# A change to a kernel

A Trainium2 kernel in raw Bass. Each change is traced through the code before it is run; then its result is given, and at the end why.

## The inputs

The reference program's inputs, by name, type and shape:

~~~text
L0_attn_X: float32 [2, 1024, 128]
L0_attn_W_qkv: float32 [128, 3072]
L0_attn_W_out: float32 [1024, 128]
L0_ffn_norm_weight: float32 [128]
L0_ffn_router_w: float32 [8, 128]
L0_ffn_sw1: float32 [128, 512]
L0_ffn_sb1: float32 [512]
L0_ffn_sw2: float32 [512, 128]
L0_ffn_sb2: float32 [128]
L0_ffn_ew1: float32 [8, 128, 512]
L0_ffn_eb1: float32 [8, 512]
L0_ffn_ew2: float32 [8, 512, 128]
L0_ffn_eb2: float32 [8, 128]
L1_attn_Wq: float32 [2048, 128]
L1_attn_Wk: float32 [2048, 128]
L1_attn_Wv: float32 [2048, 128]
L1_attn_Wo: float32 [128, 2048]
L1_attn_lambda_q1: float32 [8, 128]
L1_attn_lambda_k1: float32 [8, 128]
L1_attn_lambda_q2: float32 [8, 128]
L1_attn_lambda_k2: float32 [8, 128]
L1_attn_rms_scale: float32 [256]
L1_ffn_w1_w: float32 [512, 128]
L1_ffn_w1_s: float32 [512]
L1_ffn_w2_w: float32 [512, 128]
L1_ffn_w2_s: float32 [512]
L1_ffn_h1_w: float32 [512, 512]
L1_ffn_h1_s: float32 [512]
L1_ffn_h2_w: float32 [512, 512]
L1_ffn_h2_s: float32 [512]
L1_ffn_w3_w: float32 [128, 512]
L1_ffn_w3_s: float32 [128]
~~~

## The kernel

This version passes the check below. Parts that the changes do not touch are left out, as marked.

~~~python
import math
from contextlib import ExitStack
import concourse.bass as bass
from concourse import mybir
F32 = mybir.dt.float32
F32R = mybir.dt.float32r
ALU = mybir.AluOpType
ACT = mybir.ActivationFunctionType
AX = mybir.AxisListType
P = 128
EPS_LN = 1e-5
EPS_RMS0 = 1e-8
# ... lines 13 to 15 left out
BANK = 512
def sandwich_kernel(nc, t, out):
    B, SEQ, D = t["x"].shape
    TOK = B * SEQ
    NT = TOK // P
    NC = TOK // BANK
    TPC = BANK // P
    KT = SEQ // P
    H0, DH0 = t["l0_wv"].shape[0], 64
# ... lines 25 to 28 left out
    HID = t["ffn0_w1"].shape[2]
    HT = HID // P
    SLOTS = B * KT
    assert D == P and B == 2 and KT == 8 and SEQ == 2 * BANK and HT == 4
    ctx = ExitStack()
    with ctx:
        def sem(name):
            return ctx.enter_context(nc.semaphore(name))
        def sb_in(scope):
            used = [0]
            def buffer(name, shape, dt=F32):
                if name is None:
# ... lines 41 to 49 left out
                return scope.enter_context(nc.sbuf_tensor(name, shape, dt))
            return buffer
        pads = []
        KB = 1024
        LOW = 94 * KB
        A0_END = 129 * KB
        ps_s = ctx.enter_context(nc.psum_tensor("ps_s", [P, 2, 2, BANK], F32))
        ps_t = ctx.enter_context(nc.psum_tensor("ps_t", [P, 2, BANK], F32))
        ps_o = ctx.enter_context(nc.psum_tensor("ps_o", [P, BANK], F32))
        ps_m = ctx.enter_context(nc.psum_tensor("ps_m", [P, BANK], F32))
        sb = sb_in(ctx)
        X = sb("X", [P, NT, D])
        ident = sb("ident", [P, P])
        xT_hi = sb("xT_hi", [P, TOK], F32R)
        xT_lo = sb("xT_lo", [P, TOK], F32R)
        stats = sb("stats", [P, 4, TPC, 6])
        mv = sb("mv", [P, 4, TPC, 2])
        rstd = sb("rstd", [P, 4, TPC])
        xhat = sb("xhat", [P, TPC, D])
        xst = [sb(f"xst{i}", [P, TPC, D]) for i in range(2)]
        ones = sb("ones", [P, P])
        minus_half = sb("minus_half", [P, TPC])
        Y = sb("Y", [P, NT, D])
        Yflat = Y[:, :, :].rearrange("p t d -> p (t d)")
# ... lines 74 to 82 stand in the diff
        a0_kh = [sb(f"a0_kh{b}", [P, SEQ], F32R) for b in range(B)]
        a0_kl = [sb(f"a0_kl{b}", [P, SEQ], F32R) for b in range(B)]
        a0_v = [sb(f"a0_v{b}", [P, KT, 2 * DH0], F32R) for b in range(B)]
        a0_p = [sb(f"a0_p{i}", [P, SEQ]) for i in range(4)]
        a0_pth = [sb(f"a0_pth{i}", [P, KT, BANK], F32R) for i in range(2)]
        a0_ptl = [sb(f"a0_ptl{i}", [P, KT, BANK], F32R) for i in range(2)]
        a0_o = [sb(f"a0_o{i}", [P, BANK]) for i in range(2)]
        a0_negmax = sb("a0_negmax", [P, 4])
        a0_sum = sb("a0_sum", [P, 4])
        a0_rsum = sb("a0_rsum", [P, 4])
        sb(None, A0_END)
        scope.close()
        scope = ExitStack()
        sb = sb_in(scope)
        f0_w1_hi = sb("f0_w1_hi", [P, NE, HID], F32R)
        f0_w1_lo = sb("f0_w1_lo", [P, NE, HID], F32R)
        f0_w2 = sb("f0_w2", [P, NE, HT, D])
        f0_b1 = sb("f0_b1", [P, NE, HT])
        f0_b2 = sb("f0_b2", [NE, D])
        f0_nw = sb("f0_nw", [P, 1])
        f0_rw = sb("f0_rw", [P, NR])
        f0_nT = [sb(f"f0_nT{i}", [P, BANK]) for i in range(2)]
        f0_h = [[sb(f"f0_h{i}{j}", [P, BANK]) for j in range(HT)] for i in range(2)]
        f0_rank = sb("f0_rank", [P, NR])
# ... lines 107 to 121 left out
        sb = sb_in(scope)
# ... lines 123 to 152 left out
        a1_r = sb("a1_r", [P, 2])
        scope.close()
        scope = ExitStack()
        sb = sb_in(scope)
        f1_a = [sb(f"f1_a{i}", [P, BANK]) for i in range(2)]
        f1_f = [sb(f"f1_f{i}", [P, BANK]) for i in range(4)]
        f1_hi = [[[sb(f"f1_hi{i}{k}{j}", [P, BANK], F32R) for j in range(HT)] for k in range(2)] for i in range(2)]
        f1_lo = [[[sb(f"f1_lo{i}{k}{j}", [P, BANK], F32R) for j in range(HT)] for k in range(2)] for i in range(2)]
        f1_y = [sb(f"f1_y{i}", [P, BANK]) for i in range(2)]
        sb(None, LOW)
        f1_raw = sb("f1_raw", [P, 2 * HID + 2 * HT * HID + HT * D])
        f1_w = sb("f1_w", [P, 2 * HID + 2 * HT * HID + HT * D], F32R)
        f1_s = sb("f1_s", [P, 4 * HT + 1])
        assert (2 * f1_w.shape[1] + f1_s.shape[1]) <= 6 * WC + 8 * SEQ
        scope.close()
        f1_w12 = f1_w[:, 0:2 * HID].rearrange("p (w n) -> p w n", w=2)
        f1_wh = f1_w[:, 2 * HID:2 * HID + 2 * HT * HID].rearrange("p (w k n) -> p w k n", w=2, k=HT)
        f1_w3 = f1_w[:, 2 * HID + 2 * HT * HID:].rearrange("p (k n) -> p k n", k=HT)
        x_dram = t["x"].rearrange("b (t p) d -> p (b t) d", p=P)
        out_dram = out.rearrange("b (t p) d -> p (b t) d", p=P)
        S = {name: ctx.enter_context(nc.semaphore(name)) for name in (
            "pool_step", "norm_var", "norm_rstd", "waited", "x_lo", "x_turned", "x_hi", "ident_ready", "xst_ready",
            "y_zero", "y0_turned", "x1_ready", "dve_step", "out_stored", "x_final",
# ... lines 176 to 181 stand in the diff
            "a1_split_in", "a1_split_hi", "a1_split_lo", "a1_exped", "a1_scores", "a1_combined", "a1_pt_lo",
            "a1_turned", "a1_o_normed", "a1_pv", "a1_added", "a1_ot_in", "a1_ot_out", "a1_out_in",
            "a1_lprod_ready", "a1_lsum_in", "a1_w_lo", "a1_lexped", "a1_wo_scaled", "a1_pt_hi", "a1_negmaxed",
            "a1_squared", "a1_lam_loaded", "a1_rsummed", "a1_c_ready", "a1_rms_ready", "a1_w_hi",
            "a1_wo_loaded", "a1_rms_loaded", "a1_rms_eps",
            "f1_loaded", "f1_w_ready", "f1_gelued", "f1_pre", "f1_split", "f1_hidden", "f1_y_out", "f1_down",
            "f1_y_used", "f1_y_turned", "f1_s_loaded", "f1_gated", "f1_silued", "f1_hi_ready",
        )}
        S["x_loaded"] = [ctx.enter_context(nc.semaphore(f"x_loaded{i}")) for i in range(NC)]
        S["f0_w1_loaded"] = [ctx.enter_context(nc.semaphore(f"f0_w1_loaded{i}")) for i in range(NE)]
        S["a1_w_loaded"] = [ctx.enter_context(nc.semaphore(f"a1_w_loaded{i}")) for i in range(B)]
        def from0(count):
            return max(count, 0) if isinstance(count, int) else count
        def row(ap, h):
            if isinstance(h, int):
                return ap[h]
            return ap[bass.ds(h, 1)].rearrange("a p n -> (a p) n")
        def heads(eng, count, body):
            body(0, True, False)
            with eng.Fori(1, count - 1) as h:
                body(h, False, False)
            body(count - 1, False, True)
        class Count:
# ... lines 205 to 231 left out
        def norm_apply(dve, n, par, src, dst):
            dve.wait_ge(S["norm_rstd"], n + 1)
            for i in range(TPC):
                ins = dve.tensor_scalar(dst(i), src(i), mv[:, par, i, 0:1], rstd[:, par, i:i + 1],
                                        ALU.subtract, ALU.mult)
# ... lines 237 to 246 left out
        def norm_rstd_rms(pool, n, par):
            pool.wait_ge(S["norm_var"], n + 1)
            pool.sem_inc(S["waited"], 1)
            pool.tensor_scalar(rstd[:, par, :], mv[:, par, :, 1], 1 + EPS_RMS0, EPS_LN * EPS_RMS0, ALU.mult, ALU.add)\
# ... lines 251 to 267 left out
        def norm_pair(dve, stage, n, c, src):
            for i in range(2):
# ... lines 270 to 275 left out
                elif stage == 1:
                    norm_apply(dve, n + i, par, from_tile, staged).then_inc(S["dve_step"], 1)
                    dve_steps.next()
                elif stage == 2:
# ... lines 280 to 284 left out
                elif stage == 3:
# ... lines 286 to 300 left out
        def turn_act(act, k, c, scale=1.0):
            act.wait_ge(S["x_turned"], k + 1)
            act.activation(xT_hi[:, c * BANK:(c + 1) * BANK], ps_t[:, c % 2, :], ACT.Copy, scale=scale)\
                .then_inc(S["x_hi"], 1)
        def turn_dve(dve, k, c, src):
            dve.wait_ge(S["x_hi"], k + 1)
            cols = slice(c * BANK, (c + 1) * BANK)
            dve.tensor_tensor(xT_lo[:, cols], src, xT_hi[:, cols], ALU.subtract).then_inc(S["x_lo"], 1)
# ... lines 309 to 313 left out
        def input_act(act):
            for c in range(NC):
                act.wait_ge(S["x_turned"], c + 1)
                act.activation(xT_f[:, c * BANK:(c + 1) * BANK], ps_t[:, c % 2, :], ACT.Copy)
# ... lines 318 to 321 left out
            for c in range(NC):
                dve.wait_ge(S["x_loaded"][c], 16)
                x_tile = lambda i: tile(X, c * TPC + i)
                norm_stats(dve, NORM_IN + c, c % 2, x_tile)
                dve.wait_ge(S["x_turned"], from0(c - 1))
                norm_apply(dve, NORM_IN + c, c % 2, x_tile, lambda i: tile(xst[c % 2], i))\
                    .then_inc(S["xst_ready"], 1)
                if c:
                    turn_dve(dve, TURN_IN + c - 1, c - 1, ps_t[:, (c - 1) % 2, :])
            turn_dve(dve, TURN_IN + NC - 1, NC - 1, ps_t[:, (NC - 1) % 2, :])
        def input_pool(pool):
            pool.memset(minus_half[:, :], -0.5).then_inc(S["pool_step"], 1)
            pool.wait_ge(S["pool_step"], pool_steps.next())
            pool.sem_inc(S["waited"], 1)
            pool.memset(ident[:, :], 0.0).then_inc(S["ident_ready"], 1)
            pool.wait_ge(S["ident_ready"], 1)
            pool.affine_select(out=ident[:, :], in_=ident[:, :], compare_op=ALU.not_equal, fill=1.0, base=0,
                               pattern=[[-1, P]], channel_multiplier=1).then_inc(S["ident_ready"], 1)
            for c in range(NC):
                norm_rstd(pool, NORM_IN + c, c % 2)
        def input_sp(sp):
            for c in range(NC):
                sp.dma_start(X[:, c * TPC:(c + 1) * TPC, :], x_dram[:, c * TPC:(c + 1) * TPC, :])\
                    .then_inc(S["x_loaded"][c], 16)
# ... lines 346 to 366 stand in the diff
                z -= 1
            if (z >= 0 and A0_PIECES[z][0] == "out") or (z < 0 and not first):
                pe.wait_ge(S["a0_out_added"], a0_outs(h, z))
            else:
                pe.wait_ge(S["a0_split_lo"], a0_splits(h, z, last))
        def first_bank(i):
            return ps_s[:, i % 4 // 2, i % 2, :]
        def a0_pe_split(pe, piece, ps_m=ps_m):
            kind, b, half = piece
            if kind == "v":
                for j in range(TPC):
# ... lines 378 to 388 stand in the diff
            pe.matmul(ps_m[:, :], a0_wo[:, :], a0_o[par][:, :], start=True, stop=True).then_inc(S["a0_out_in"], 1)
        def a0_pe_turn(pe, g, q):
            pe.wait_ge(S["a0_p_normed"], g + 1)
            for half in range(2):
                pe.wait_ge(S["a0_pt_lo"], from0(2 * g + (half - 1)))
                for j in range(4):
                    k0 = (half * 4 + j) * P
                    ins = pe.transpose(ps_t[:, half, j * P:(j + 1) * P], a0_p[q % 4][:, k0:k0 + P], ident[:, :])
                ins.then_inc(S["a0_turned"], 1)
        def a0_pe_pv(pe, n, of_head, quarter):
            if quarter == 0:
                pe.wait_ge(S["a0_pt_lo"], 8 * n + 8)
                pe.wait_ge(S["a0_o_out"], n)
            b, par = of_head // 2, of_head % 2
            for kt in range(2 * quarter, 2 * quarter + 2):
                pe.matmul(ps_o[:, :], a0_v[b][:, kt, :], a0_pth[par][:, kt, :], start=kt == 0, stop=False)
                ins = pe.matmul(ps_o[:, :], a0_v[b][:, kt, :], a0_ptl[par][:, kt, :], start=False, stop=kt == KT - 1)
            if quarter == 3:
                ins.then_inc(S["a0_pv"], 1)
        def a0_pe(pe):
            pe.wait_ge(S["x_lo"], NC)
            pe.wait_ge(S["a0_w_lo"], 1)
            for i, s in enumerate(A0_NEXT):
                a0_pe_split(pe, A0_PIECES[s], first_bank(i))
            pe.wait_ge(S["a0_wv_loaded"], 16)
            def body(h, first, last):
                for s in range(SLOTS):
# ... lines 416 to 422 stand in the diff
                        queries = a0_q[b][:, q * P:(q + 1) * P]
                        pe.matmul(ps_s[:, s % 2, half, :], queries, a0_kh[b][:, k], start=True, stop=False)
                        ins = pe.matmul(ps_s[:, s % 2, half, :], queries, a0_kl[b][:, k], start=False, stop=True)
                    ins.then_inc(S["a0_scores"], 1)
                    piece = a0_piece(s, first, last)
                    if piece is not None:
                        a0_bank_free(pe, h, s, first, last)
                        if piece[0] == "out":
                            if s == 11:
# ... lines 432 to 438 stand in the diff
                            a0_pe_split(pe, piece)
                    if not (first and s < 2):
                        a0_pe_turn(pe, g - 2, (s - 2) % SLOTS)
                    n, quarter = (s - 6) // 4, (s - 6) % 4
                    if not (first and n < 0):
                        if s in (6, 14):
                            pe.wait_ge(S["a0_split_lo"], a0_splits(h, s - 1, last))
                        a0_pe_pv(pe, h * 4 + n, n % 4, quarter)
            heads(pe, H0, body)
            g, n = H0 * SLOTS, H0 * 4
            for i in range(2):
                a0_pe_turn(pe, g - 2 + i, SLOTS - 2 + i)
                a0_pe_pv(pe, n - 2, 2, 2 + i)
            pe.wait_ge(S["a0_exped"], g)
            for c in range(2):
                y0_turn(pe, c)
            for quarter in range(4):
                a0_pe_pv(pe, n - 1, 3, quarter)
                if quarter == 1:
                    pe.wait_ge(S["a0_out_added"], n - 2)
                    a0_pe_out(pe, n - 2, 0)
            pe.wait_ge(S["a0_out_added"], n - 1)
            a0_pe_out(pe, n - 1, 1)
        def a0_act_split(act, count, piece, ps_m=ps_m):
            kind, b, half = piece
            cols = slice(half * BANK, (half + 1) * BANK)
            act.wait_ge(S["a0_split_in"], count)
# ... lines 466 to 475 stand in the diff
            cols = slice(half * BANK, (half + 1) * BANK)
            dve.wait_ge(S["a0_split_hi"], count)
            if kind == "v":
# ... lines 479 to 490 stand in the diff
        def a0_act(act):
            for i, s in enumerate(A0_NEXT):
                a0_act_split(act, i + 1, A0_PIECES[s], first_bank(i))
            def pt_hi(g, q):
                for half in range(2):
                    act.wait_ge(S["a0_turned"], 2 * g + (half + 1))
                    act.activation(a0_pth[(q // 4) % 2][a0_pt_part(q, half)],
                                   ps_t[:, half, :].rearrange("p (t c) -> p t c", c=P), ACT.Copy)\
                        .then_inc(S["a0_pt_hi"], 1)
            def o_out(n, par):
                act.wait_ge(S["a0_pv"], n + 1)
                act.wait_ge(S["a0_out_in"], from0(n - 1))
                act.activation(a0_o[par][:, :], ps_o[:, :], ACT.Copy).then_inc(S["a0_o_out"], 1)
            def body(h, first, last):
                for s in range(SLOTS):
                    g = h * SLOTS + s
                    if s % 4 == 2 and not (first and s < 10):
                        o_out(h * 4 + (s - 10) // 4, (s - 10) // 4 % 2)
                    piece = a0_piece(s, first, last)
                    if piece is not None and piece[0] != "out":
                        a0_act_split(act, a0_splits(h, s, last), piece)
                    if not (first and s < 2):
                        q = (s - 2) % SLOTS
# ... lines 514 to 526 left out
        def a0_dve(dve):
            for i, s in enumerate(A0_NEXT):
                a0_dve_split(dve, i + 1, A0_PIECES[s], first_bank(i))
            def pt_lo(g, q):
                for half in range(2):
                    dve.wait_ge(S["a0_pt_hi"], 2 * g + (half + 1))
                    at = a0_pt_part(q, half)
                    dve.tensor_tensor(a0_ptl[(q // 4) % 2][at], ps_t[:, half, :].rearrange("p (t c) -> p t c", c=P),
                                      a0_pth[(q // 4) % 2][at], ALU.subtract).then_inc(S["a0_pt_lo"], 1)
            def add_out(n, of_head):
                dve.wait_ge(S["a0_out_in"], n + 1)
                dve.wait_ge(S["a0_out_added"], n)
                y = Yflat[:, of_head * BANK:(of_head + 1) * BANK]
                dve.tensor_tensor(y, ps_m[:, :], y, ALU.add).then_inc(S["a0_out_added"], 1)
            def rsum(g, s):
                col = slice(s % 4, s % 4 + 1)
# ... lines 543 to 545 left out
            def body(h, first, last):
                for s in range(SLOTS):
# ... lines 548 to 553 left out
                    piece = a0_piece(s, first, last)
                    if piece is not None and piece[0] == "out":
                        add_out(h * 4 + piece[1], piece[1] % 4)
                    elif piece is not None:
                        a0_dve_split(dve, a0_splits(h, s, last), piece)
# ... lines 559 to 563 left out
            pt_lo(g - 2, SLOTS - 2)
            pt_lo(g - 1, SLOTS - 1)
            dve.wait_ge(S["y0_turned"], 2)
            y0_norm(dve, 0, 0)
            add_out(n - 2, 2)
            y0_norm(dve, 1, 0)
            y0_norm(dve, 2, 0)
            add_out(n - 1, 3)
        def a0_pool(pool):
            def weights(h):
                pool.wait_ge(S["a0_wqk_loaded"], h * 16 + 16)
                pool.sem_inc(S["waited"], 1)
                pool.tensor_scalar(a0_wqk_hi[:, :], a0_wqk_raw[:, :], 1.0, 0.0, ALU.mult, ALU.add)\
                    .then_inc(S["a0_w_hi"], 1)
                pool.wait_ge(S["a0_w_hi"], h + 1)
                pool.tensor_tensor(a0_wqk_lo[:, :], a0_wqk_raw[:, :], a0_wqk_hi[:, :], ALU.subtract)\
                    .then_inc(S["a0_w_lo"], 1)
            weights(0)
            def scale(g, s):
                pool.wait_ge(S["a0_rsummed"], g + 1)
                pool.sem_inc(S["waited"], 1)
                pool.tensor_scalar(a0_p[s % 4][:, :], a0_p[s % 4][:, :], a0_rsum[:, s % 4:s % 4 + 1], 1.0,
                                   ALU.mult, ALU.mult).then_inc(S["a0_p_normed"], 1)
            def body(h, first, last):
# ... lines 588 to 594 stand in the diff
            heads(pool, H0, body)
            scale(H0 * SLOTS - 1, SLOTS - 1)
        def a0_load_first(sp):
            sp.dma_start(a0_wqk_raw[:, :], t["l0_wqk"][0]).then_inc(S["a0_wqk_loaded"], 16)
            sp.dma_start(a0_wv[:, :], t["l0_wv"][0]).then_inc(S["a0_wv_loaded"], 16)
# ... lines 600 to 614 stand in the diff
            return ps_s[:, c // 2, c % 2, :]
        def y0_turn(pe, c):
            pe.wait_ge(S["a0_out_added"], 4 * (H0 - 1) + c + 1)
            for i in range(TPC):
                ins = pe.transpose(y0_bank(c)[:, i * P:(i + 1) * P], Yflat[:, (c * TPC + i) * P:(c * TPC + i + 1) * P],
                                   ident[:, :])
            ins.then_inc(S["y0_turned"], 1)
        def y0_norm(dve, stage, pair):
            norm_pair(dve, stage, NORM_A0 + 4 * pair, 2 * pair, lambda i, k: bank_tile(y0_bank(2 * pair + i), k))
        def f0_pre_pe(pe):
            y0_turn(pe, 2)
            y0_turn(pe, 3)
            for c in range(NC):
                pe.wait_ge(S["xst_ready"], NC + c + 1)
                turn_pe(pe, TURN_A0 + c, c, lambda i: xst[c % 2][:, i, :])
                if c:
                    logits_pe(pe, c - 1)
            logits_pe(pe, NC - 1)
            pe.wait_ge(S["f0_comb_ready"], 1)
            for i in range(NT):
                ins = pe.transpose(ps_s[0:NE, i // 8, i // 4 % 2, (i % 4) * P:(i % 4 + 1) * P], f0_comb[:, i, :],
                                   ident[:, :])
            ins.then_inc(S["f0_combT_in"], 1)
            pe.wait_ge(S["f0_combT_ready"], 1)
# ... lines 639 to 643 left out
        def logits_pe(pe, c):
            pe.wait_ge(S["f0_nT_ready"], c + 1)
            for i in range(TPC):
                k = (c * TPC + i) * NR
                ins = pe.matmul(ps_m[:, k:k + NR], f0_nT[c % 2][:, i * P:(i + 1) * P], f0_rw[:, :], start=True, stop=True)
            ins.then_inc(S["f0_logits"], 1)
        def f0_pre_act(act):
            act.wait_ge(S["a0_out_added"], 4 * H0)
            act.wait_ge(S["f0_small_loaded"], 16 * 4)
            def w1_hi(e):
                act.wait_ge(S["f0_w1_loaded"][e], 16)
                act.activation(f0_w1_hi[:, e, :], f0_w1_raw[:, e, :], ACT.Copy).then_inc(S["f0_w1_hi_ready"], 1)
            for c in range(NC):
# ... lines 657 to 661 left out
                act.activation(f0_nT[c % 2][:, :], ps_t[:, c % 2, :], ACT.Copy, scale=f0_nw[:, 0:1])\
                    .then_inc(S["f0_nT_ready"], 1)
                turn_act(act, TURN_A0 + c, c, scale=f0_nw[:, 0:1])
            act.wait_ge(S["f0_logits"], NC)
            act.activation(f0_prob[:, :, :], ps_m[:, 0:NT * NR].rearrange("p (t e) -> p t e", e=NR), ACT.Exp,
                           scale=-1.0).then_inc(S["f0_exped"], 1)
            w1_hi(NE - 1)
            act.wait_ge(S["f0_combT_in"], 1)
            act.activation(f0_combT[:, :], ps_s[0:NE, :, :, :], ACT.Copy).then_inc(S["f0_combT_ready"], 1)
            act.wait_ge(S["f0_bias_in"], 1)
            act.activation(Y[:, :, :], ps_s[:, :, :, :], ACT.Copy).then_inc(S["f0_y_started"], 1)
        def f0_pre_dve(dve):
# ... lines 674 to 699 left out
            for k, p in ((0, f0_prob), (1, f0_left)):
                step(dve.tensor_reduce(f0_top[k][:, :], p[:, :, :], AX.X, ALU.max))
                step(dve.tensor_tensor(f0_tmp[:, :, :], p[:, :, :], over_e(f0_top[k]), ALU.is_equal))
                step(dve.tensor_tensor(f0_tmp2[:, :, :], f0_tmp[:, :, :], rank, ALU.mult))
                step(dve.tensor_reduce(f0_idx[:, :], f0_tmp2[:, :, :], AX.X, ALU.max))
                step(dve.tensor_tensor(f0_one[k][:, :, :], f0_tmp2[:, :, :], over_e(f0_idx), ALU.is_equal))
                if k == 0:
                    step(dve.scalar_tensor_tensor(out=f0_left[:, :, :], in0=f0_one[0][:, :, :], scalar=-4.0,
                                                  in1=f0_prob[:, :, :], op0=ALU.mult, op1=ALU.add))
# ... lines 709 to 711 left out
            for k in range(2):
                step(dve.tensor_tensor(f0_top[k][:, :], f0_top[k][:, :], f0_idx[:, :], ALU.mult))
                step(dve.tensor_tensor(f0_one[k][:, :, :], f0_one[k][:, :, :], over_e(f0_top[k]), ALU.mult))
# ... lines 715 to 717 left out
        def f0_pre_pool(pool):
# ... lines 719 to 723 left out
            for e in range(NE):
                pool.wait_ge(S["f0_w1_hi_ready"], e + 1)
                pool.tensor_tensor(f0_w1_lo[:, e, :], f0_w1_raw[:, e, :], f0_w1_hi[:, e, :], ALU.subtract)\
# ... lines 727 to 733 left out
        def f0_pe(pe):
# ... lines 735 to 737 left out
            with pe.Fori(0, NC) as c:
                x = bass.ds(c * BANK, BANK)
                def up(e):
                    pe.wait_ge(S["f0_w1_lo_ready"], e + 1)
                    for ht in range(HT):
# ... lines 743 to 747 left out
                        w = slice(ht * P, (ht + 1) * P)
                        pe.matmul(bank, f0_w1_hi[:, e, w], xT_hi[:, x], start=True, stop=False)
                        pe.matmul(bank, f0_w1_hi[:, e, w], xT_lo[:, x], start=False, stop=False)
                        pe.matmul(bank, f0_w1_lo[:, e, w], xT_hi[:, x], start=False, stop=True)\
# ... lines 752 to 774 left out
        def f0_dve(dve):
            dve.wait_ge(S["f0_y_started"], 1)
            with dve.Fori(0, NC) as c:
                dve_steps.enter(c, 4)
                for e in range(NE):
                    dve.wait_ge(S["f0_down"], c * NE + (e + 1))
                    dve.wait_ge(S["f0_added"], c * NE + e)
                    for i in range(TPC):
                        y = Y[:, bass.ds(c * TPC + i, 1), :]
                        w = f0_comb[:, bass.ds(c * TPC + i, 1), e:e + 1].rearrange("p a b -> p (a b)")
                        ins = dve.scalar_tensor_tensor(out=y, in0=bank_tile(ps_t[:, e % 2, :], i), scalar=w, in1=y,
                                                       op0=ALU.mult, op1=ALU.add)
# ... lines 787 to 801 left out
        A1_FIRST = [piece for slot in HALF_BODY for piece in slot]
        NP1 = len(A1_FIRST)
        def a1_pieces(s, last):
            if last and s >= KT:
                return []
            return [(kind, 1 if s < KT else 0, half) for kind, half in HALF_BODY[s % KT]]
        def a1_splits(h, s, last, of_slot=99):
            n = sum(len(a1_pieces(z, last)) for z in range(s)) + min(of_slot, len(a1_pieces(s, last)) if s >= 0 else 0)
            return h * (2 * NP1) + (NP1 + n)
        def a1_pe_piece(pe, piece, ps_m=ps_m):
            kind, b, half = piece
            if kind == V:
                w = slice(4 * DH1, 4 * DH1 + DV1)
                for j in range(2):
                    k0 = b * SEQ + (half * 2 + j) * P
                    dst = ps_m[:, j * DV1:(j + 1) * DV1]
                    pe.matmul(dst, xT_hi[:, k0:k0 + P], a1_w_hi[b][:, w], start=True, stop=False)
                    pe.matmul(dst, xT_hi[:, k0:k0 + P], a1_w_lo[b][:, w], start=False, stop=False)
                    ins = pe.matmul(dst, xT_lo[:, k0:k0 + P], a1_w_hi[b][:, w], start=False, stop=True)
            else:
                w = slice(kind * DH1, (kind + 1) * DH1)
                x = slice(b * SEQ + half * BANK, b * SEQ + (half + 1) * BANK)
                pe.matmul(ps_m[:, :], a1_w_hi[b][:, w], xT_hi[:, x], start=True, stop=False)
                pe.matmul(ps_m[:, :], a1_w_hi[b][:, w], xT_lo[:, x], start=False, stop=False)
                ins = pe.matmul(ps_m[:, :], a1_w_lo[b][:, w], xT_hi[:, x], start=False, stop=True)
            ins.then_inc(S["a1_split_in"], 1)
        def a1_piece_parts(piece, ps_m):
            kind, b, half = piece
            if kind == V:
                tiles = slice(2 * half, 2 * half + 2)
                return (a1_vh[b][:, tiles, :], a1_vl[b][:, tiles, :],
                        ps_m[:, :].rearrange("p (t c) -> p t c", t=2), 1.0)
            cols = slice(half * BANK, (half + 1) * BANK)
            return (a1_hi[b][kind][:, cols], a1_lo[b][kind][:, cols], ps_m[:, :],
                    DH1 ** -0.5 if kind in (Q1, Q2) else 1.0)
        def a1_act_piece(act, count, piece, ps_m=ps_m):
            hi, lo, src, scale = a1_piece_parts(piece, ps_m)
            act.wait_ge(S["a1_split_in"], count)
            act.activation(hi, src, ACT.Copy, scale=scale).then_inc(S["a1_split_hi"], 1)
        def a1_dve_piece(dve, count, piece, ps_m=ps_m):
            hi, lo, src, scale = a1_piece_parts(piece, ps_m)
            dve.wait_ge(S["a1_split_hi"], count)
            if scale == 1.0:
                ins = dve.tensor_tensor(lo, src, hi, ALU.subtract)
            else:
                ins = dve.scalar_tensor_tensor(out=lo, in0=src, scalar=scale, in1=hi, op0=ALU.mult, op1=ALU.subtract)
            ins.then_inc(S["a1_split_lo"], 1)
        def a1_pe_scores(pe, g, b, q, m):
            pe.wait_ge(S["a1_exped"], from0(2 * g + (m - 1)))
            for half in range(2):
                k = slice(half * BANK, (half + 1) * BANK)
                qs = slice(q * P, (q + 1) * P)
# ... lines 854 to 877 left out
        def a1_pe_turn_o(pe, g, par):
            pe.wait_ge(S["a1_o_normed"], g + 1)
            pe.wait_ge(S["a1_added"], g)
            for j in range(2):
                ins = pe.transpose(ps_m[:, j * P:(j + 1) * P], a1_on[par][:, j * P:(j + 1) * P], ident[:, :])
            ins.then_inc(S["a1_ot_in"], 1)
        def a1_pe_out(pe, g, par, b):
            pe.wait_ge(S["a1_ot_out"], g + 1)
            for j in range(2):
                ins = pe.matmul(ps_m[:, 2 * P:3 * P], a1_ot[par][:, j * P:(j + 1) * P], a1_wo[b][:, j, :],
                                start=j == 0, stop=j == 1)
            ins.then_inc(S["a1_out_in"], 1)
        def a1_pe(pe):
# ... lines 891 to 899 left out
            for i, (kind, half) in enumerate(A1_FIRST):
                pe.wait_ge(S["a1_split_lo"], from0(i - 3))
                a1_pe_piece(pe, (kind, 0, half), first_bank(i))
# ... lines 903 to 947 left out
        def a1_act(act):
# ... lines 949 to 953 left out
            for i, (kind, half) in enumerate(A1_FIRST):
                a1_act_piece(act, i + 1, (kind, 0, half), first_bank(i))
            def at_hi(g):
                act.wait_ge(S["a1_pv"], g)
                for half in range(2):
                    act.wait_ge(S["a1_turned"], 2 * g + (half + 1))
                    act.activation(a1_ath[:, half * 4:half * 4 + 4, :],
                                   ps_t[:, half, :].rearrange("p (t c) -> p t c", c=P), ACT.Copy)\
                        .then_inc(S["a1_pt_hi"], 1)
            def ot_out(g, par):
                act.wait_ge(S["a1_ot_in"], g + 1)
                act.activation(a1_ot[par][:, :], ps_m[:, 0:2 * P], ACT.Copy).then_inc(S["a1_ot_out"], 1)
# ... lines 966 to 969 left out
            def sum_square(g, par):
                act.wait_ge(S["a1_pv"], g + 1)
                act.activation(a1_sq[:, :], ps_o[:, 0:DV1], ACT.Square, scale=a1_rsum[:, par, 0:1],
                               accum_out=a1_ss[:, par:par + 1]).then_inc(S["a1_squared"], 1)
            def body(h, first, last):
                for s in range(SLOTS):
# ... lines 976 to 985 left out
                    for i, piece in enumerate(a1_pieces(s, last)):
                        a1_act_piece(act, a1_splits(h, s, last, i + 1), piece)
# ... lines 988 to 997 left out
        def a1_dve(dve):
# ... lines 999 to 1007 left out
            dve.tensor_tensor(a1_lprod[:, :, :], lam[:, :, 0, :], lam[:, :, 1, :], ALU.mult)\
                .then_inc(S["a1_lprod_ready"], 1)
            dve.wait_ge(S["a1_lexped"], 1)
            step(dve.tensor_tensor(a1_neglam[:, :], a1_lexp[:, 1, :], a1_lexp[:, 0, :], ALU.subtract))
            step(dve.tensor_scalar(a1_neglam[:, :], a1_neglam[:, :], -LAMBDA_INIT, None, ALU.add))
            for i, (kind, half) in enumerate(A1_FIRST):
                a1_dve_piece(dve, i + 1, (kind, 0, half), first_bank(i))
# ... lines 1015 to 1018 left out
            def at_lo(g):
                for half in range(2):
                    dve.wait_ge(S["a1_pt_hi"], 2 * g + (half + 1))
                    tiles = slice(half * 4, half * 4 + 4)
                    dve.tensor_tensor(a1_atl[:, tiles, :], ps_t[:, half, :].rearrange("p (t c) -> p t c", c=P),
                                      a1_ath[:, tiles, :], ALU.subtract).then_inc(S["a1_pt_lo"], 1)
            def add_out(g, tok_tile):
                dve.wait_ge(S["a1_out_in"], g + 1)
                y = Y[:, tok_tile, :]
                dve.tensor_tensor(y, ps_m[:, 2 * P:3 * P], y, ALU.add).then_inc(S["a1_added"], 1)
            def factors(g, h, par):
# ... lines 1030 to 1035 left out
                dve.scalar_tensor_tensor(out=a1_c[:, par:par + 1], in0=a1_rsum[:, par, 1:2],
                                         scalar=a1_sum[:, par, 0:1], in1=a1_neglam[:, bass.ds(h, 1)],
                                         op0=ALU.mult, op1=ALU.mult).then_inc(S["a1_c_ready"], 1)
            def combine(g, par):
                dve.wait_ge(S["a1_c_ready"], g + 1)
                p1, p2 = (a1_p[par][m][:, :] for m in range(2))
                dve.scalar_tensor_tensor(out=p1, in0=p2, scalar=a1_c[:, par:par + 1], in1=p1,
                                         op0=ALU.mult, op1=ALU.add).then_inc(S["a1_combined"], 1)
            def norm_o(g, par):
                dve.wait_ge(S["a1_rms_ready"], g + 1)
                dve.wait_ge(S["a1_ot_in"], from0(g - 1))
                dve.tensor_scalar(a1_on[par][:, :], ps_o[:, 0:DV1], a1_r[:, par:par + 1], a1_rsum[:, par, 0:1],
                                  ALU.mult, ALU.mult).then_inc(S["a1_o_normed"], 1)
# ... lines 1049 to 1083 left out
        def a1_pool(pool):
            def weights(count, h, b):
                pool.wait_ge(S["a1_w_loaded"][b], h * 16 + 16)
                pool.sem_inc(S["waited"], 1)
                pool.tensor_scalar(a1_w_hi[b][:, :], a1_w_raw[b][:, :], 1.0, 0.0, ALU.mult, ALU.add)\
                    .then_inc(S["a1_w_hi"], 1)
                pool.wait_ge(S["a1_w_hi"], count)
                pool.tensor_tensor(a1_w_lo[b][:, :], a1_w_raw[b][:, :], a1_w_hi[b][:, :], ALU.subtract)\
                    .then_inc(S["a1_w_lo"], 1)
            def out_weights(h, b):
# ... lines 1094 to 1096 left out
                for j in range(2):
                    ins = pool.tensor_scalar(a1_wo[b][:, j, :], a1_wo_raw[:, j, :], a1_rms[:, j:j + 1],
                                             1.0 - LAMBDA_INIT, ALU.mult, ALU.mult)
# ... lines 1100 to 1104 left out
            def rms(g, par):
# ... lines 1106 to 1108 left out
                pool.tensor_scalar(r, a1_ss[:, par:par + 1], 1.0 / DV1, EPS_RMS1, ALU.mult, ALU.add).then_inc(S["a1_rms_eps"], 1)
# ... lines 1110 to 1159 left out
        def f1_weights(pool, part):
            n = f1_w.shape[1] // 6 + 1
            ws = slice(part * n, min((part + 1) * n, f1_w.shape[1]))
            if part == 0:
                pool.wait_ge(S["f1_loaded"], 32)
            pool.tensor_scalar(f1_w[:, ws], f1_raw[:, ws], 1.0, 0.0, ALU.mult, ALU.add).then_inc(S["f1_w_ready"], 1)
# ... lines 1166 to 1170 left out
        def f1_pe(pe):
# ... lines 1172 to 1175 left out
            def first_layer(p, i):
                pe.wait_ge(S["x_lo"], TURN_A1 + 2 * p + i + 1)
                x = slice((2 * p + i) * BANK, (2 * p + i + 1) * BANK)
                for ht in range(HT):
                    for w in range(2):
# ... lines 1181 to 1183 left out
                        elif p:
                            pe.wait_ge(S["f1_gelued"], p * F1_HIDDEN)
                        cols = slice(ht * P, (ht + 1) * P)
                        pe.matmul(f1_bank(use), f1_w12[:, w, cols], xT_hi[:, x], start=True, stop=False)
                        pe.matmul(f1_bank(use), f1_w12[:, w, cols], xT_lo[:, x], start=False, stop=True)\
                            .then_inc(S["f1_pre"], 1)
            def hidden_layer(p, layer, i):
                for ot in range(HT):
# ... lines 1192 to 1196 left out
                    cols = slice(ot * P, (ot + 1) * P)
                    for kt in range(HT):
                        if ot == 0:
                            pe.wait_ge(S["f1_split"], p * F1_SPLIT + 2 * HT * layer + HT * i + kt + 1)
                        w = f1_wh[:, layer, kt, cols]
# ... lines 1202 to 1204 left out
            def last_layer(p, i):
                pe.wait_ge(S["f1_y_out"], 2 * p)
                bank = (ps_o, ps_m)[i]
# ... lines 1208 to 1234 left out
        def f1_act(act):
# ... lines 1236 to 1238 left out
            def silu(p, j):
# ... lines 1240 to 1242 left out
                act.activation(f1_a[j % 2][:, :], f1_bank(2 * j), ACT.Silu, scale=f1_s[:, ht:ht + 1])\
                    .then_inc(S["f1_silued"], 1)
            def gelu(p, layer, i, ot):
                k = 2 * HT * layer + HT * i + ot
                item = 2 * HT + k
                scale = f1_s[:, HT * (layer + 2) + ot:HT * (layer + 2) + ot + 1]
                act.wait_ge(S["f1_hidden"], p * F1_HIDDEN + k + 1)
                act.wait_ge(S["f1_split"], p * F1_SPLIT + item - 3)
                act.activation(f1_f[item % 4][:, :], f1_bank(k), ACT.Gelu, scale=scale)
                act.activation(f1_hi[i][1 - layer][ot][:, :], f1_bank(k), ACT.Gelu, scale=scale)\
                    .then_inc(S["f1_gelued"], 1)
            def body(p, first):
# ... lines 1255 to 1265 left out
                for i in range(2):
                    act.wait_ge(S["f1_down"], 2 * p + i + 1)
                    act.wait_ge(S["f1_y_turned"], 2 * p)
                    act.activation(f1_y[i][:, :], (ps_o, ps_m)[i][:, :], ACT.Copy, scale=f1_s[:, 4 * HT:4 * HT + 1])\
                        .then_inc(S["f1_y_out"], 1)
            f1_pairs(body)
        def f1_dve(dve):
            for c in range(2):
                turn_dve(dve, TURN_A1 + c, c, ps_t[:, c % 2, :])
            def gate(p, j):
# ... lines 1276 to 1279 left out
                dve.scalar_tensor_tensor(out=f1_f[j % 4][:, :], in0=f1_bank(2 * j + 1), scalar=f1_s[:, HT + ht:HT + ht + 1],
                                         in1=f1_a[j % 2][:, :], op0=ALU.mult, op1=ALU.mult).then_inc(S["f1_gated"], 1)
            def low(p, item):
# ... lines 1283 to 1287 left out
                dve.tensor_tensor(f1_lo[i][stage % 2][kt][:, :], f1_f[item % 4][:, :], f1_hi[i][stage % 2][kt][:, :],
                                  ALU.subtract).then_inc(S["f1_split"], 1)
            def body(p, first):
                for j in range(2 * HT):
                    gate(p, j)
                    if j:
                        low(p, j - 1)
                low(p, 2 * HT - 1)
# ... lines 1296 to 1299 left out
                for item in range(2 * HT, 4 * HT):
                    low(p, item)
# ... lines 1302 to 1304 left out
                for item in range(4 * HT, 6 * HT):
                    low(p, item)
# ... lines 1307 to 1319 left out
        def f1_pool(pool):
            def body(p, first):
                for j in range(2 * HT):
                    pool.wait_ge(S["f1_gated"], p * 2 * HT + j + 1)
                    pool.tensor_scalar(f1_hi[j // HT][0][j % HT][:, :], f1_f[j % 4][:, :], 1.0, 0.0, ALU.mult, ALU.add)\
# ... lines 1325 to 1345 left out
        def _(dve):
# ... lines 1347 to 1353 left out
        def _(pe):
# ... lines 1355 to 1361 left out
        def _(act):
# ... lines 1363 to 1369 left out
        def _(pool):
# ... lines 1371 to 1377 left out
        def _(sp):
            input_sp(sp)
            f0_load_early(sp)
            a0_sp(sp)
            f0_sp(sp)
            a1_sp(sp)
            f1_load_sp(sp)
            f1_sp(sp)
def kernel(**inputs):
    import numpy as np
    import concourse.bacc as bacc
    from concourse import mybir as mb
    from concourse.bass_utils import run_bass_kernel_spmd
    w = {k: np.asarray(v) for k, v in inputs.items()}
    D, H0, DH0, H1, HID, E = 128, 16, 64, 8, 512, 8
    qkv = w["L0_attn_W_qkv"].reshape(D, H0, DH0, 3).transpose(3, 1, 0, 2)
    wo0 = w["L0_attn_W_out"].reshape(H0, DH0, D)
    w1 = np.concatenate([w["L0_ffn_ew1"], w["L0_ffn_sw1"][None]])
    w2 = np.concatenate([w["L0_ffn_ew2"], w["L0_ffn_sw2"][None]])
    b1 = np.concatenate([w["L0_ffn_eb1"], w["L0_ffn_sb1"][None]])
    b2 = np.concatenate([w["L0_ffn_eb2"], w["L0_ffn_sb2"][None]])
    by_head = lambda a: a.reshape(H1, 2 * D, D).transpose(0, 2, 1)
    q, k, v = (by_head(w[f"L1_attn_W{n}"]) for n in "qkv")
    lam = np.stack([w[f"L1_attn_lambda_{n}"].T for n in ("q1", "k1", "q2", "k2")], axis=1)
    tiled = lambda a: a.T.reshape(-1, D, a.shape[0]).transpose(1, 0, 2).reshape(D, -1)
# ... lines 1403 to 1409 stand in the diff
        "ffn0_w2": w2.reshape(E + 1, HID // D, D, D).transpose(2, 0, 1, 3),
        "ffn0_b1": b1.reshape(E + 1, HID // D, D).transpose(2, 0, 1),
        "ffn0_b2": b2,
        "ffn0_nw": w["L0_ffn_norm_weight"].reshape(D, 1),
        "ffn0_rw": w["L0_ffn_router_w"].T,
        "l1_w": np.concatenate([q, k, v], axis=2),
        "l1_wo": w["L1_attn_Wo"].reshape(D, H1, 2, D).transpose(1, 3, 2, 0).reshape(H1, D, 2 * D),
        "l1_lam": lam,
        "l1_rms": col(w["L1_attn_rms_scale"]),
        "ffn1_w": np.concatenate([tiled(w[f"L1_ffn_{n}_w"]) for n in ("w1", "w2", "h1", "h2", "w3")], axis=1),
        "ffn1_s": np.concatenate([col(w[f"L1_ffn_{n}_s"]) for n in ("w1", "w2", "h1", "h2", "w3")], axis=1),
    }
    arrays = {k: np.ascontiguousarray(a) for k, a in arrays.items()}
    nc = bacc.Bacc("TRN2", target_bir_lowering=False, num_devices=1)
    aps = {k: nc.dram_tensor(f"in_{k}", a.shape, mb.dt.from_np(a.dtype), kind="ExternalInput").ap()
           for k, a in arrays.items()}
    out = nc.dram_tensor("out", w["L0_attn_X"].shape, mb.dt.from_np(np.dtype("float32")), kind="ExternalOutput").ap()
    sandwich_kernel(nc, aps, out)
    r = run_bass_kernel_spmd(nc, [{f"in_{k}": a for k, a in arrays.items()}], core_ids=[0])
    return r.results[0]["out"]
~~~

## The check

Each version is built for the chip and then run in the instruction-level simulator with its race detector on. The run must end, and the outputs must be finite and agree with the reference within bounds. A version can fail by a data race, a semaphore race, a deadlock, NaN or inf, wrong values, a read of memory that it has not written, or a refusal by the build. The simulator fills memory that was never written with NaN and refuses most reads of bytes that still belong to an earlier tile.

## Change 1, to the kernel above

~~~diff
--- before.py
+++ after.py
@@ -74,9 +74,9 @@
         scope = ExitStack()
         sb = sb_in(scope)
         xT_f = sb("xT_f", [P, TOK])
-        a0_wqk_raw = sb("a0_wqk_raw", [P, 4 * DH0])
-        a0_wqk_hi = sb("a0_wqk_hi", [P, 4 * DH0], F32R)
-        a0_wqk_lo = sb("a0_wqk_lo", [P, 4 * DH0], F32R)
+        a0_wqk_raw = sb("a0_wqk_raw", [P, 2 * DH0])
+        a0_wqk_hi = sb("a0_wqk_hi", [P, 2 * DH0], F32R)
+        a0_wqk_lo = sb("a0_wqk_lo", [P, 2 * DH0], F32R)
         a0_wv = sb("a0_wv", [P, 2 * DH0])
         a0_wo = sb("a0_wo", [P, D])
         a0_q = [sb(f"a0_q{b}", [P, SEQ], F32R) for b in range(B)]
@@ -176,6 +176,7 @@
             "a0_out_added", "a0_split_lo", "a0_split_in", "a0_o_out", "a0_out_in", "a0_p_normed", "a0_pt_lo",
             "a0_turned", "a0_pv", "a0_w_lo", "a0_wv_loaded", "a0_exped", "a0_scores", "a0_wo_loaded",
             "a0_split_hi", "a0_pt_hi", "a0_negmaxed", "a0_rsummed", "a0_wqk_loaded", "a0_w_hi",
+            "a0_kh_copied", "a0_kl_copied",
             "f0_comb_ready", "f0_combT_in", "f0_combT_ready", "f0_small_loaded", "f0_bias_in", "f0_nT_ready",
             "f0_logits", "f0_exped", "f0_w1_hi_ready", "f0_y_started", "f0_w1_lo_ready", "f0_w2_loaded",
             "f0_relued", "f0_up", "f0_added", "f0_down",
@@ -346,21 +347,21 @@
                 if c == 0:
                     a0_load_first(sp)
         A0_PIECES = {
-            0: ("k", 1, 0), 1: ("k", 1, 1), 2: ("q", 1, 0), 3: ("out", -2), 4: ("v", 0, 0), 5: ("v", 0, 1),
-            6: ("q", 1, 1), 7: ("out", -1), 8: ("v", 1, 0), 9: ("k", 0, 0), 10: ("k", 0, 1), 11: ("out", 0),
-            12: ("v", 1, 1), 13: ("q", 0, 0), 14: ("q", 0, 1), 15: ("out", 1)}
-        A0_NEXT = (9, 10, 13, 14)
-        A0_SPLITS = [s for s in range(SLOTS) if A0_PIECES[s][0] != "out"]
+            0: ("qk", 1, 0), 2: ("v", 0, 0), 3: ("out", -2), 4: ("qk", 1, 1), 5: ("v", 0, 1), 7: ("out", -1),
+            8: ("v", 1, 0), 10: ("qk", 0, 0), 11: ("out", 0), 12: ("qk", 0, 1), 13: ("v", 1, 1), 15: ("out", 1)}
+        A0_NEXT = (10, 12)
+        UPPER, LOWER = slice(0, DH0), slice(DH0, 2 * DH0)
+        A0_SPLITS = [s for s in A0_PIECES if A0_PIECES[s][0] != "out"]
         def a0_piece(s, first, last):
-            piece = A0_PIECES[s]
-            if (first and piece[0] == "out" and piece[1] < 0) or (last and s in A0_NEXT):
+            piece = A0_PIECES.get(s)
+            if piece is None or (first and piece[0] == "out" and piece[1] < 0) or (last and s in A0_NEXT):
                 return None
             return piece
         def a0_splits(h, s, last):
             n = sum(1 for z in A0_SPLITS if z <= s and not (last and z in A0_NEXT))
             return h * len(A0_SPLITS) + (len(A0_NEXT) + n)
         def a0_outs(h, s):
-            return h * 4 + (sum(1 for z in range(s + 1) if A0_PIECES[z][0] == "out") - 2)
+            return h * 4 + (sum(1 for z in A0_PIECES if z <= s and A0_PIECES[z][0] == "out") - 2)
         def a0_bank_free(pe, h, s, first, last):
             z = s - 1
             while z >= 0 and a0_piece(z, first, last) is None:
@@ -378,11 +379,10 @@
                     k0 = b * SEQ + half * BANK + j * P
                     ins = pe.matmul(ps_m[:, j * P:(j + 1) * P], xT_f[:, k0:k0 + P], a0_wv[:, :], start=True, stop=True)
             else:
-                w = slice(0, 2 * DH0) if kind == "q" else slice(2 * DH0, 4 * DH0)
                 x = slice(b * SEQ + half * BANK, b * SEQ + (half + 1) * BANK)
-                pe.matmul(ps_m[:, :], a0_wqk_hi[:, w], xT_hi[:, x], start=True, stop=False)
-                pe.matmul(ps_m[:, :], a0_wqk_hi[:, w], xT_lo[:, x], start=False, stop=False)
-                ins = pe.matmul(ps_m[:, :], a0_wqk_lo[:, w], xT_hi[:, x], start=False, stop=True)
+                pe.matmul(ps_m[:, :], a0_wqk_hi[:, :], xT_hi[:, x], start=True, stop=False)
+                pe.matmul(ps_m[:, :], a0_wqk_hi[:, :], xT_lo[:, x], start=False, stop=False)
+                ins = pe.matmul(ps_m[:, :], a0_wqk_lo[:, :], xT_hi[:, x], start=False, stop=True)
             ins.then_inc(S["a0_split_in"], 1)
         def a0_pe_out(pe, n, par):
             pe.wait_ge(S["a0_o_out"], n + 1)
@@ -416,7 +416,8 @@
                     g = h * SLOTS + s
                     b, q = s // KT, s % KT
                     if s in (0, KT):
-                        pe.wait_ge(S["a0_split_lo"], a0_splits(h, s - 1, last))
+                        pe.wait_ge(S["a0_kh_copied"], 64 * h + (32 if s == 0 else 64))
+                        pe.wait_ge(S["a0_kl_copied"], 64 * h + (32 if s == 0 else 64))
                     pe.wait_ge(S["a0_exped"], from0(g - 1))
                     for half in range(2):
                         k = slice(half * BANK, (half + 1) * BANK)
@@ -432,7 +433,7 @@
                                 pe.wait_ge(S["a0_wo_loaded"], h * 16 + 16)
                             a0_pe_out(pe, h * 4 + piece[1], piece[1] % 2)
                         else:
-                            if s == 4:
+                            if s == 2:
                                 pe.wait_ge(S["a0_wv_loaded"], h * 16 + 16)
                             if s == A0_NEXT[0]:
                                 pe.wait_ge(S["a0_w_lo"], h + 2)
@@ -466,10 +467,9 @@
             if kind == "v":
                 src = ps_m[:, :].rearrange("p (t c) -> p t c", c=P)[:, :, 0:DH0]
                 ins = act.activation(a0_v[b][:, half * TPC:(half + 1) * TPC, 0:DH0], src, ACT.Copy)
-            elif kind == "q":
-                ins = act.activation(a0_q[b][:, cols], ps_m[:, :], ACT.Copy, scale=DH0 ** -0.5)
             else:
-                ins = act.activation(a0_kh[b][:, cols], ps_m[:, :], ACT.Copy)
+                act.activation(a0_q[b][UPPER, cols], ps_m[UPPER, :], ACT.Copy, scale=DH0 ** -0.5)
+                ins = act.activation(a0_kh[b][LOWER, cols], ps_m[LOWER, :], ACT.Copy)
             ins.then_inc(S["a0_split_hi"], 1)
         def a0_dve_split(dve, count, piece, ps_m=ps_m):
             kind, b, half = piece
@@ -479,12 +479,10 @@
                 src = ps_m[:, :].rearrange("p (t c) -> p t c", c=P)[:, :, DH0:2 * DH0]
                 v = a0_v[b][:, half * TPC:(half + 1) * TPC, :]
                 ins = dve.tensor_tensor(v[:, :, DH0:2 * DH0], src, v[:, :, 0:DH0], ALU.subtract)
-            elif kind == "q":
-                low = a0_q[b][DH0:2 * DH0, cols]
-                ins = dve.scalar_tensor_tensor(out=low, in0=ps_m[DH0:2 * DH0, :], scalar=DH0 ** -0.5, in1=low,
-                                               op0=ALU.mult, op1=ALU.subtract)
             else:
-                ins = dve.tensor_tensor(a0_kl[b][:, cols], ps_m[:, :], a0_kh[b][:, cols], ALU.subtract)
+                dve.scalar_tensor_tensor(out=a0_q[b][LOWER, cols], in0=ps_m[UPPER, :], scalar=DH0 ** -0.5,
+                                         in1=a0_q[b][UPPER, cols], op0=ALU.mult, op1=ALU.subtract)
+                ins = dve.tensor_tensor(a0_kl[b][LOWER, cols], ps_m[LOWER, :], a0_kh[b][LOWER, cols], ALU.subtract)
             ins.then_inc(S["a0_split_lo"], 1)
         def a0_pt_part(q, half):
             return slice(None), slice(half * 4, half * 4 + 4), slice((q % 4) * P, (q % 4 + 1) * P)
@@ -588,7 +586,7 @@
                 for s in range(SLOTS):
                     g = h * SLOTS + s
                     if s == 7 and not last:
-                        pool.wait_ge(S["a0_split_in"], a0_splits(h, 6, last))
+                        pool.wait_ge(S["a0_split_in"], a0_splits(h, 4, last))
                         weights(h + 1)
                     if not (first and s < 1):
                         scale(g - 1, (s - 1) % SLOTS)
@@ -600,15 +598,35 @@
         def f0_load_early(sp):
             for e in range(NE):
                 sp.dma_start(f0_w1_raw[:, e, :], t["ffn0_w1"][:, e, :]).then_inc(S["f0_w1_loaded"][e], 16)
+        def a0_copy_k(sp, m, split, piece):
+            _, b, half = piece
+            cols = slice(half * BANK, (half + 1) * BANK)
+            sp.wait_ge(S["a0_split_lo"], split)
+            if isinstance(m, int) and m == 0:
+                pass
+            else:
+                sp.wait_ge(S["a0_kh_copied"], m * 16)
+                sp.wait_ge(S["a0_kl_copied"], m * 16)
+            sp.dma_start(a0_kh[b][UPPER, cols], a0_kh[b][LOWER, cols]).then_inc(S["a0_kh_copied"], 16)
+            sp.dma_start(a0_kl[b][UPPER, cols], a0_kl[b][LOWER, cols]).then_inc(S["a0_kl_copied"], 16)
         def a0_sp(sp):
+            for i, s in enumerate(A0_NEXT):
+                a0_copy_k(sp, i, i + 1, A0_PIECES[s])
             def body(h, first, last):
                 if not last:
                     sp.wait_ge(S["a0_w_lo"], h + 1)
                     sp.dma_start(a0_wqk_raw[:, :], row(t["l0_wqk"], h + 1)).then_inc(S["a0_wqk_loaded"], 16)
+                m = 4 * h + 2
+                for s in (0, 4):
+                    a0_copy_k(sp, m, a0_splits(h, s, last), A0_PIECES[s])
+                    m = m + 1
                 sp.wait_ge(S["a0_out_in"], h * 4)
                 sp.dma_start(a0_wo[:, :], row(t["l0_wo"], h)).then_inc(S["a0_wo_loaded"], 16)
                 if not last:
-                    sp.wait_ge(S["a0_split_in"], a0_splits(h, 12, last))
+                    for s in A0_NEXT:
+                        a0_copy_k(sp, m, a0_splits(h, s, last), A0_PIECES[s])
+                        m = m + 1
+                    sp.wait_ge(S["a0_split_in"], a0_splits(h, 13, last))
                     sp.dma_start(a0_wv[:, :], row(t["l0_wv"], h + 1)).then_inc(S["a0_wv_loaded"], 16)
             heads(sp, H0, body)
         def y0_bank(c):
@@ -1403,7 +1421,7 @@
     col = lambda a: a.reshape(-1, D).T
     arrays = {
         "x": w["L0_attn_X"],
-        "l0_wqk": np.concatenate([qkv[0], qkv[0], qkv[1], qkv[1]], axis=2),
+        "l0_wqk": np.concatenate([qkv[0], qkv[1]], axis=2),
         "l0_wv": np.concatenate([qkv[2], qkv[2]], axis=2),
         "l0_wo": np.concatenate([wo0, wo0], axis=1),
         "ffn0_w1": w1.transpose(1, 0, 2),
~~~

### Trace

1. Hunks in order.
- `a0_wqk_raw/hi/lo` shrink from 256 to 128 columns.
- Two semaphores appear, `a0_kh_copied` and `a0_kl_copied`.
- `A0_PIECES` becomes 12 entries over 16 slots, `A0_NEXT` becomes (10, 12), and `UPPER` = 0:64 and `LOWER` = 64:128 are added. `a0_piece`, `a0_splits` and `a0_outs` adapt.
- `a0_pe_split` uses all 128 weight columns for a "qk" piece.
- `a0_pe` waits on the copy semaphores at s = 0 and 8. The wv wait moves to s == 2.
- `a0_act_split` writes `a0_q[UPPER]` and `a0_kh[LOWER]`.
- `a0_dve_split` writes `a0_q[LOWER]` and `a0_kl[LOWER]`.
- The pool's weight wait names slot 4.
- SP gains `a0_copy_k`, two SBUF-to-SBUF DMAs per piece, and the wv reload waits on slot 13.
- The host array `l0_wqk` becomes q|k.

2. Weights. The host gives [16, 128, 128]: 64 columns of q, then 64 of k. `a0_wqk_raw` is [P, 128], so the load matches. The matmul output has 128 partitions: q on 0..63, k on 64..127. Its three products share one bank, start on the first and stop on the last. The buffers only shrink, so no space sum is needed.

3. Arithmetic. ACT writes q_hi*scale to rows 0..63 of `a0_q`. DVE writes `in0=ps_m[UPPER]` times scale minus `a0_q[UPPER]` to rows 64..127. A score contracts 128 rows, so with k_hi in both halves of `a0_kh` it gives q_hi·k_hi + q_lo·k_hi, and `a0_kl` adds the k_lo terms. The algebra is right provided the upper halves hold copies.

4. DVE operands. The first instruction has one PSUM input at 0, one SBUF input at 0, and an output starting at partition 64. The Trainium skill's page on VectorE describes the hold and the hang between instructions with two SBUF tensor inputs in different quadrants; here each instruction has only one SBUF tensor, so that hazard is absent. Both ACT instructions precede the `a0_split_hi` increment on the same FIFO engine, and DVE increments `a0_split_lo` on its second.

5. Split counts. `A0_SPLITS` = 0, 2, 4, 5, 8, 10, 12, 13, eight per head, with 2 before the loop. For h = 0: s = 0 gives 3, s = 2 gives 4, s = 4 gives 5, s = 13 gives 10. For h = 1, s = 0 gives 11, which continues from 10. In the last head s = 10 and 12 drop out, and s = 13 gives 8h + 8, with six issued after 8h + 2. Consistent.

6. Output counts. Slots 3, 7, 11, 15 are "out". For h = 1, s = 0, `a0_bank_free` has z = -1 and waits `a0_outs` = 4 - 2 = 2. Head 0 issued outputs 0 and 1, so 2 is met. For s = 2, z walks from 1 to 0 and waits on that split. In the last head s = 11 walks 10, 9, then 8, which is "v". `A0_PIECES[z]` is indexed only where an entry exists.

7. Copy counts. Before the loop m = 0 and 1 bring both semaphores to 32, and PE at h = 0, s = 0 waits 32. In body 0, m = 2, 3 bring 64, which s = 8 waits for; m = 4, 5 bring 96 = 64*1 + 32 for the next head. Each later copy first waits `m * 16`, so no increment of a later copy can stand in for an earlier one. In the last head at h = 15, m = 62 and 63 end at 1024 = 64*15 + 64. Closed by those numbers.

8. Can SP block PE? SP in body h copies s = 0 and s = 4, then waits `a0_out_in` at 4h. Outputs -2 and -1 run at s = 3 and 7, while PE needs only the s = 0 and s = 4 copies before s = 8, already issued. `a0_wo` is needed at s = 11, after 4h is reached. The copies of 10 and 12 follow, and the wv reload waits on split 13, which PE reaches without them. The wqk load for h+1 comes at the start of body h and feeds the pool at slot 7. No cycle.

9. Overwrites. `a0_kh[0]` is rewritten after piece 10, after PE's scores of slots 0..7. `a0_kh[1]` is rewritten after piece 0, which stands behind slot 15's scores. The previous copy out of LOWER was awaited by PE at s = 0 or 8, before the piece that lets ACT write again. `a0_v[0]` is rewritten at 2 and 5, its readers being slots 6..13; `a0_v[1]` at 8 and 13, its readers slots 14 to next 5. The pool may overwrite the weights after split 4, the head's last use of them. The first banks of `ps_s` are free at s = 0, since copy count 32 implies `a0_split_lo` 2.

10. Is the new DMA legal? `sp.dma_start(a0_kh[b][UPPER, cols], a0_kh[b][LOWER, cols])` has both sides declared F32R, as does the `a0_kl` line. The Trainium skill's DMA page lists cast during DMA as SWDGE only, enforced at build time, and adds that a float32r source is read as float32, so a float32r destination always casts. Equal declared dtypes therefore do not exempt this copy: it counts as float32 to float32r, and SP is HWDGE. No bitcast to F32 stands on either side.

11. Do the printed neighbours offer a counterexample? The printed SP loads go to `a0_wqk_raw`, `a0_wv`, `a0_wo`, `f0_w1_raw`, all F32 by declaration or default where shown, and F32R tensors are made by compute engines. No printed DMA writes an F32R tensor. The partition ranges 64..127 to 0..63 are otherwise plain and in bounds.

12. Weighing. Schedule, counts, algebra and reuse order all hold on the printed lines. The one fault is the operand type of the two new SP copies, which is met while the kernel is being built, ahead of any run-time effect. The forecast is a refusal by the build at the first `a0_copy_k`. The remaining doubt is whether the builder lets an F32R-to-F32R copy through as a plain move, in which case the rest would likely pass.

Verdict before the run: the build refuses it (chance of passing: 12 in 100).

### Result

The version was refused by the build.

~~~text
ValueError: only gpsimd can initiate dmas that cast (dtypes that differ, or float32r to float32r), but attempted to cast in_=AP(tensor=SBTensorHandle(name='a0_kh0', shape=VecI64([128, 1024]), dtype=dt.float32r, base_partition=0, manual_sbuf_range=None, manual_base_name=None, donated_from=None), offset=65536, ap=[[1024, 64], [1, 512]], const_val=None, runtime_checks=(), dep_tracking_offset=None) to out=AP(tensor=SBTensorHandle(name='a0_kh0', shape=VecI64([128, 1024]), dtype=dt.float32r, base_partition=0, manual_sbuf_range=None, manual_base_name=None, donated_from=None), offset=0, ap=[[1024, 64], [1, 512]], const_val=None, runtime_checks=(), dep_tracking_offset=None)
  line 1395, in sandwich_kernel: @block.sync
  line 1399, in _: a0_sp(sp)
  line 614, in a0_sp: a0_copy_k(sp, i, i + 1, A0_PIECES[s])
  line 610, in a0_copy_k: sp.dma_start(a0_kh[b][UPPER, cols], a0_kh[b][LOWER, cols]).then_inc(S["a0_kh_copied"], 16)
~~~

## Trying a fix

Step 10 found this fault. The message's `a0_kh0` copy, from offset 65536 = 64 * 1024 to offset 0, is the first `a0_copy_k` call, with m = 0. The `a0_kl` line has the same slip, so both copies must be issued by `pool`, after splits it can safely await.

~~~diff
--- before.py
+++ after.py
@@ -578,4 +578,6 @@
                     .then_inc(S["a0_w_lo"], 1)
             weights(0)
+            for i, s in enumerate(A0_NEXT):
+                a0_copy_k(pool, i, i + 1, A0_PIECES[s])
             def scale(g, s):
                 pool.wait_ge(S["a0_rsummed"], g + 1)
@@ -591,4 +593,7 @@
                     if not (first and s < 1):
                         scale(g - 1, (s - 1) % SLOTS)
+                    if s in (0, 4) or (s in A0_NEXT and not last):
+                        m = 4 * h + (2 + ((0, 4) + A0_NEXT).index(s))
+                        a0_copy_k(pool, m, a0_splits(h, s, last), A0_PIECES[s])
             heads(pool, H0, body)
             scale(H0 * SLOTS - 1, SLOTS - 1)
@@ -599,32 +604,23 @@
             for e in range(NE):
                 sp.dma_start(f0_w1_raw[:, e, :], t["ffn0_w1"][:, e, :]).then_inc(S["f0_w1_loaded"][e], 16)
-        def a0_copy_k(sp, m, split, piece):
+        def a0_copy_k(pool, m, split, piece):
             _, b, half = piece
             cols = slice(half * BANK, (half + 1) * BANK)
-            sp.wait_ge(S["a0_split_lo"], split)
+            pool.wait_ge(S["a0_split_lo"], split)
             if isinstance(m, int) and m == 0:
                 pass
             else:
-                sp.wait_ge(S["a0_kh_copied"], m * 16)
-                sp.wait_ge(S["a0_kl_copied"], m * 16)
-            sp.dma_start(a0_kh[b][UPPER, cols], a0_kh[b][LOWER, cols]).then_inc(S["a0_kh_copied"], 16)
-            sp.dma_start(a0_kl[b][UPPER, cols], a0_kl[b][LOWER, cols]).then_inc(S["a0_kl_copied"], 16)
+                pool.wait_ge(S["a0_kh_copied"], m * 16)
+                pool.wait_ge(S["a0_kl_copied"], m * 16)
+            pool.dma_start(a0_kh[b][UPPER, cols], a0_kh[b][LOWER, cols]).then_inc(S["a0_kh_copied"], 16)
+            pool.dma_start(a0_kl[b][UPPER, cols], a0_kl[b][LOWER, cols]).then_inc(S["a0_kl_copied"], 16)
         def a0_sp(sp):
-            for i, s in enumerate(A0_NEXT):
-                a0_copy_k(sp, i, i + 1, A0_PIECES[s])
             def body(h, first, last):
                 if not last:
                     sp.wait_ge(S["a0_w_lo"], h + 1)
                     sp.dma_start(a0_wqk_raw[:, :], row(t["l0_wqk"], h + 1)).then_inc(S["a0_wqk_loaded"], 16)
-                m = 4 * h + 2
-                for s in (0, 4):
-                    a0_copy_k(sp, m, a0_splits(h, s, last), A0_PIECES[s])
-                    m = m + 1
                 sp.wait_ge(S["a0_out_in"], h * 4)
                 sp.dma_start(a0_wo[:, :], row(t["l0_wo"], h)).then_inc(S["a0_wo_loaded"], 16)
                 if not last:
-                    for s in A0_NEXT:
-                        a0_copy_k(sp, m, a0_splits(h, s, last), A0_PIECES[s])
-                        m = m + 1
                     sp.wait_ge(S["a0_split_in"], a0_splits(h, 13, last))
                     sp.dma_start(a0_wv[:, :], row(t["l0_wv"], h + 1)).then_inc(S["a0_wv_loaded"], 16)
~~~

GpSimd may issue casting DMAs, and values already rounded to F32R should keep their bits. Copies keep m = 4h + 2 to 4h + 5. The new risk is a cycle: Pool waits on split s after `scale(g - 1)`, while PE reaches that piece needing only scales before g - 2, so none appears. Left-out ACT and DVE order, and a fault the refusal hid, remain the doubt. Chance of passing: 75 in 100.

The patched version passed the check.

The run confirms that GpSimd may issue both float32r copies and that the counts hold in their new place; the patched version was not run on a chip. The patch cures the fault for the check. "must be issued by `pool`" is too strong: the message keeps for GpSimd only the DMAs that cast, and a float32-to-float32 move is none. Given up is SP's independence: where slot s has a "qk" piece, `scale(g)` now stands behind Pool's wait for that piece's split.

## Why change 1 failed

The rule comes from the builder's message, and the Trainium skill's DMA page agrees: a float32r source is read as float32, so a float32r destination always casts, and a cast needs GpSimd. Before the change no DMA filled these rows. The host array held k twice, so one matmul gave k on all 128 partitions, and ACT and DVE wrote both halves of `a0_kh` and `a0_kl`.

On a chip. The build refuses this version, so no program exists and nothing reaches a chip.

The trace in hindsight. The forecast of the trace was right. Step 10 decided it, by noting that equal float32r types on an SP DMA still count as a cast. Step 11 is false in its list: "The printed SP loads go to `a0_wqk_raw`, `a0_wv`, `a0_wo`, `f0_w1_raw`" leaves out `X`, which `input_sp` loads with `sp.dma_start`. `X` is F32 by default, so the conclusion stands. The same step leans on the left-out declaration of `f0_w1_raw`. The refusal settles the doubt in step 12 about a plain F32R move. The pass of the patched version agrees, in the simulator, with the counts and reuse orders of steps 5 to 7 and 9. It does not test step 8, since the copies no longer stand in SP's order.

To carry over. When a change adds a DMA, check both dtypes and the issuing engine: dtypes that differ count as a cast, and so does float32r to float32r, and only GpSimd may issue a DMA that casts. If the DMA moves to GpSimd, check that its waits there need no later work of the Pool stream.
